# A change to a kernel

A Trainium2 kernel in raw Bass. Each change is traced through the code before it is run; then its result is given, and at the end why.

## The inputs

From the reference program:

~~~python
kernel_name = 'mk_rec_standalone_d1_rec_r8_3a41ec'
~~~

The reference program's inputs, by name, type and shape:

~~~text
r_x: float32 [512, 32, 128]
r_noise: float32 [512, 32, 8]
L0_rec_ln1_w: float32 [128]
L0_rec_ln1_b: float32 [128]
L0_rec_ln2_w: float32 [128]
L0_rec_ln2_b: float32 [128]
L0_rec_Wq: float32 [4, 128, 32]
L0_rec_Wk: float32 [4, 128, 32]
L0_rec_Wv: float32 [4, 128, 32]
L0_rec_Wo: float32 [128, 128]
L0_rec_bo: float32 [128]
L0_rec_Wr: float32 [128, 8]
L0_rec_br: float32 [8]
L0_rec_Wn: float32 [128, 8]
L0_rec_bn: float32 [8]
L0_rec_Wsk: float32 [128, 1]
L0_rec_bsk: float32 [1]
L0_rec_W1: float32 [8, 128, 512]
L0_rec_b1: float32 [8, 512]
L0_rec_W2: float32 [8, 512, 128]
L0_rec_b2: float32 [8, 128]
~~~

## The kernel

This version passes the check below. Parts that the changes do not touch are left out, as marked.

~~~python
from contextlib import ExitStack
import concourse.bass as bass
from concourse import mybir
ALU = mybir.AluOpType
ACT = mybir.ActivationFunctionType
AX = mybir.AxisListType
F32 = mybir.dt.float32
F32R = mybir.dt.float32r
BF16 = mybir.dt.bfloat16
U32 = mybir.dt.uint32
P = 128
EPS = 1e-5
NEG = -1e30
def wait(eng, sem, value):
    if not (isinstance(value, int) and value <= 0):
        eng.wait_ge(sem, value)
def build(nc, x, noise, ln1_w, ln1_b, ln2_w, ln2_b, Wq, Wk, Wv, Wo, bo, Wr, br, Wn, bn, Wsk, bsk,
          W1, b1, W2, b2, out):
    B, T, C = x.shape
    H, _, HS = Wq.shape
    E, _, HF = W1.shape
    K = 2
    N = B * T
    J = 4
    G = J * P
# ... lines 26 to 29 left out
    ER = N + G
    RW = 132
    LW = 96
    NL = 2 * E + 1
    FAR = 1 << 24
# ... lines 35 to 41 left out
    results = nc.dram_tensor("expert_results", [K * N, C], F32, kind="Internal").ap()
    results_t = results.rearrange("(k n p) c -> p k n c", k=K, p=P)
# ... lines 44 to 46 left out
    with ctx:
        def sb(name, shape, dt=F32):
            return ctx.enter_context(nc.sbuf_tensor(name, shape, dt))
        def sem(name):
            return ctx.enter_context(nc.semaphore(name))
        ident = sb("ident", [P, P])
        before = sb("before", [P, P], BF16)
        ones = sb("ones", [P, P], BF16)
        zeros = sb("zeros", [P, P])
# ... lines 56 to 69 stand in the diff
        xres = sb("xres", [P, N // P, C])
        noise_sb = sb("noise_sb", [P, N // P, E])
        gates = sb("gates", [P, N // P, K])
        keep = sb("keep", [P, N // P])
        gdiff = sb("gdiff", [P, N // P])
        gexp = sb("gexp", [P, N // P])
# ... lines 76 to 82 stand in the diff
        log_var = sb("log_var", [P, 2, J])
        rstd0 = sb("rstd0", [P, 2, J])
        newt_a = sb("newt_a", [P, 2, J])
# ... lines 86 to 88 left out
        z1 = sb("z1", [P, 2, J, C])
        z2 = sb("z2", [P, 2, J, C])
        hT = sb("hT", [C, G])
# ... lines 92 to 98 stand in the diff
        psum_row = sb("psum_row", [P, H, J])
        prec = sb("prec", [P, H, J])
        pn = sb("pn", [P, H, J, T])
# ... lines 102 to 108 stand in the diff
        spl = sb("spl", [P, J, E])
        nsp = sb("nsp", [P, J, E])
        noisy = sb("noisy", [P, J, E])
# ... lines 112 to 123 stand in the diff
        blocks_of = sb("blocks_of", [P, E])
        over = sb("over", [P, E, NG])
        steps512 = sb("steps512", [P, NG])
        below = sb("below", [P, E, E])
# ... lines 128 to 140 left out
        fill_u = sb("fill_u", [P, E], U32)
        region_no = sb("region_no", [P, E])
        count = sb("count", [P, E])
# ... lines 144 to 157 left out
        yT = sb("yT", [C, G])
        yin = [hhi[:, 0:K], hhi[:, K:2 * K], hlo[:, 0:K], hlo[:, K:2 * K]]
        yin = [y.rearrange("p k (j c) -> p k j c", c=C).bitcast(F32) for y in yin]
# ... lines 161 to 164 left out
        ps = ctx.enter_context(nc.psum_tensor("ps", [P, 8, 512], F32))
        s_x_in0 = sem("x_in0")
        s_x_in1 = sem("x_in1")
        s_consts_in = sem("consts_in")
        s_biases_in = sem("biases_in")
        s_ident_set = sem("ident_set")
# ... lines 171 to 176 stand in the diff
        s_raw_in = sem("raw_in")
        s_cut_high = sem("cut_high")
# ... lines 179 to 184 left out
        s_pay_zeroed = sem("pay_zeroed")
# ... lines 186 to 188 left out
        s_z1 = sem("z1_made")
# ... lines 190 to 194 left out
        s_k_made = sem("k_made")
        s_k_copied = sem("k_copied")
# ... lines 197 to 203 stand in the diff
        s_p_sum = sem("p_sum")
        s_p_inv = sem("p_inv")
        s_p_norm = sem("p_norm")
        s_pT_made = sem("pT_made")
        s_o_made = sem("o_made")
# ... lines 209 to 219 stand in the diff
        s_token_next = sem("token_next")
        s_pay_made = sem("pay_made")
# ... lines 222 to 224 left out
        s_table = sem("table")
        s_fill_u = sem("fill_u")
# ... lines 227 to 270 left out
        e_in = [s_e_in0, s_e_in1, s_e_in2, s_e_in3]
        res_out = [s_res_out0, s_res_out1, s_res_out2, s_res_out3]
# ... lines 273 to 279 stand in the diff
        pay_u = pay[:].bitcast(U32)
        blank_u = blank[:].bitcast(U32)
# ... lines 282 to 289 left out
        def blocks(eng, body):
            eng.wait_ge(s_table, TABLE)
# ... lines 292 to 299 left out
        def tiles(a, n):
            return a[:, bass.ds(n * J, J), :]
# ... lines 302 to 311 left out
        def apart(eng, *waits):
            known = [(q, v if isinstance(v, int) else eng.to_reg(v)) for q, v in waits]
            if not all(isinstance(v, int) for _, v in known):
                eng.wait_ge(s_pool_consts, 1)
            for q, v in known:
                wait(eng, q, v)
        def live(n):
            return not isinstance(n, int) or 0 <= n < NG
# ... lines 320 to 324 left out
        def upto(n):
            return min(n, NG) if isinstance(n, int) else n
        block = ctx.enter_context(nc.Block())
        @block.sync
        def _(sp):
            def load_x(n, par):
                apart(sp, (s_z1, n - 1))
                sp.dma_start(tiles(xres, n), xt[:, bass.ds(n * J, J), :]).then_inc(x_in[par], 16)
            def zero_results(n):
                sp.dma_start(results[bass.ds(n * K * G, K * G), :].rearrange("(p r) c -> p r c", p=P),
                             zeros[:].unsqueeze(1).to_broadcast([P, K * J, C])).then_inc(s_results_zeroed, 16)
            load_x(0, 0)
            load_x(1, 1)
            sp.dma_start(norm1[:, 0:1], ln1_w.unsqueeze(1)).then_inc(s_consts_in, 16)
            sp.dma_start(norm1[:, 1:2], ln1_b.unsqueeze(1)).then_inc(s_consts_in, 16)
            sp.dma_start(norm2[:, 0:1], ln2_w.unsqueeze(1)).then_inc(s_consts_in, 16)
            sp.dma_start(norm2[:, 1:2], ln2_b.unsqueeze(1)).then_inc(s_consts_in, 16)
# ... lines 342 to 344 left out
            sp.dma_start(wo[:], Wo).then_inc(s_consts_in, 16)
            sp.wait_ge(s_router_zeroed, 1)
# ... lines 347 to 356 stand in the diff
                load_x(n, 0)
                zero_results(n)
# ... lines 359 to 362 left out
            with nc.allow_non_contiguous_dma(reason="a few KB of biases"):
                for e in range(E):
                    sp.dma_start(bias_t[:, e, 0:CH], b1[e].rearrange("(k p) -> p k", p=P)).then_inc(s_biases_in, 16)
                    sp.dma_start(bias_t[:, e, CH:CH + 1], b2[e].unsqueeze(1)).then_inc(s_biases_in, 16)
            sp.wait_ge(s_biases_in, 16 * (4 + 2 * E))
            with nc.allow_non_contiguous_dma(reason="a few KB of biases"):
# ... lines 369 to 376 left out
            sp.wait_ge(s_fill_u, 1)
# ... lines 378 to 384 left out
            sp.wait_ge(s_table, TABLE)
# ... lines 386 to 388 left out
            def load_block(i, slot):
# ... lines 390 to 396 left out
                sp.dma_start(w1x[:, slot].bitcast(F32), wsplit1[bass.ds(at, P), :]).then_inc(w1_in[slot], 16)
                sp.dma_start(w2x[:, slot].bitcast(F32), wsplit2[bass.ds(at, P), :]).then_inc(w2_in[slot], 16)
# ... lines 399 to 401 left out
            def load_results(n, slot):
                apart(sp, (s_f_made, n - 3))
                for k in range(K):
                    sp.dma_start(yin[slot][:, k], results_t[:, k, bass.ds(n * J, J), :]).then_inc(f_in[slot], 16)
# ... lines 406 to 411 left out
        def _(pe):
            def transposes(to, of, ready):
                for j in range(J):
                    m = nc.tensor.transpose(to[:, j * P:(j + 1) * P], of[:, j], ident[:])
                m.then_inc(ready, 1)
            def keep_clock(times):
                for _ in range(times):
                    nc.tensor.matmul(ps[:, 0, 2 * P:4 * P], ones[:], filler[:], start=True, stop=True)
            def step(t, par):
                odd = 1 - par
                n = t
# ... lines 423 to 437 stand in the diff
                if live(n):
                    pe.wait_ge(s_z1, n + 1)
                    wait(pe, s_x1_made, n - 2)
                    transposes(ps[:, 4, :], z1[:, odd], s_z1T_made)
                n = t + 1
                if live(n):
                    pe.wait_ge(s_hT_made, n + 1)
                    nc.tensor.matmul(ps[:, 4, :], wq[:].rearrange("c h s -> c (h s)"), hT[:],
                                     start=True, stop=True).then_inc(s_q_made, 1)
                    wait(pe, s_nT_made, n - 3)
                    nc.tensor.matmul(ps[:, 6, :], wk[:].rearrange("c h s -> c (h s)"), hT[:],
                                     start=True, stop=True).then_inc(s_k_made, 1)
# ... lines 450 to 456 stand in the diff
                                m = nc.tensor.matmul(ps[h * HS:(h + 1) * HS, b, P + j * T:P + (j + 1) * T],
                                                     v_sb[b * T:(b + 1) * T, odd, j, h * HS:(h + 1) * HS],
                                                     pT[b * T:(b + 1) * T, odd, h, j, :], start=True, stop=True,
                                                     tile_position=(b * T, h * HS))
# ... lines 461 to 475 stand in the diff
                if live(n):
                    pe.wait_ge(s_z2, n + 1)
                    wait(pe, s_k_copied, upto(n + 4))
                    transposes(ps[:, 6, :], z2[:, par], s_z2T_made)
                n = t + 1
                if live(n):
                    wait(pe, s_v_copied, n)
                    for j in range(J):
                        m = nc.tensor.matmul(ps[:, 5, j * P:(j + 1) * P], hT[:, j * P:(j + 1) * P],
                                             wv[:].rearrange("c h s -> c (h s)"), start=True, stop=True)
                    m.then_inc(s_v_made, 1)
                n = t - 1
# ... lines 488 to 507 stand in the diff
                wait(pe, s_x32_made, i)
                transposes(ps[:, 5, :], xg[slot][:, :, 0:C], s_xgT_made)
            def rows_out(i):
                wait(pe, s_yT_made, i + 1)
                wait(pe, s_yrow_copied, i)
                transposes(ps[:, 6, :], yT[:].rearrange("c (j p) -> c j p", j=J), s_yrow_made)
            def first_layer(i, slot, c):
# ... lines 515 to 520 left out
                wait(pe, s_h_hi, (i - 1) * CH + c + 1)
                nc.tensor.matmul(ps[:, c, :], w_hi, xhi[:, par], start=True, stop=False)
                nc.tensor.matmul(ps[:, c, :], w_hi, xlo[:, par], start=False, stop=False)
                nc.tensor.matmul(ps[:, c, :], w_lo, xhi[:, par], start=False, stop=True).then_inc(s_h_made, 1)
            def second_layer(i, slot, c):
                w_hi = w2x[:, slot, c * P:(c + 1) * P]
                w_lo = w2x[:, slot, HF + c * P:HF + (c + 1) * P]
                if c == 0:
                    pe.wait_ge(w2_in[slot], quad(i, slot, 16) + 16)
                    wait(pe, s_yT_made, i - 1)
# ... lines 531 to 534 left out
                nc.tensor.matmul(ps[:, bank, :], w_hi, hlo[:, c], start=False, stop=(c == CH - 1)).then_inc(s_y_part, 1)
# ... lines 536 to 544 left out
            pe.wait_ge(s_route, NG * ROUTE)
# ... lines 546 to 555 left out
        def _(act):
# ... lines 557 to 566 left out
            def step(t, par):
                odd = 1 - par
# ... lines 569 to 575 left out
                which = slice(0 if live(t + 2) else 1, 2 if live(t - 2) else 1)
                if live(t + 2) or live(t - 2):
                    act.wait_ge(s_norm, (t + 2) * NORM + 3)
                    nc.scalar.activation(log_var[:, which], var_eps[:, which], ACT.Ln).then_inc(s_norm_log, 1)
                    act.wait_ge(s_norm_log, t + 3)
# ... lines 581 to 587 stand in the diff
                n = t + 1
                if live(n):
                    act.wait_ge(s_z1T_made, n + 1)
                    wait(act, s_v_made, n)
                    nc.scalar.activation(hT[:], ps[:, 4, :], ACT.Identity, bias=norm1[:, 1:2],
                                         scale=norm1[:, 0:1]).then_inc(s_hT_made, 1)
                n = t - 2
                if live(n):
                    act.wait_ge(s_norm, (t + 3) * NORM)
                    wait(act, s_z2T_made, n - 1)
                    norm_rows(z2[:, par], 1, n).then_inc(s_z2, 1)
                n = t + 2
                if live(n):
                    act.wait_ge(s_norm, (t + 3) * NORM)
                    wait(act, s_z1T_made, n - 1)
                    norm_rows(z1[:, par], 0, n).then_inc(s_z1, 1)
                n = t + 1
                if live(n):
                    act.wait_ge(s_q_made, n + 1)
                    wait(act, s_s_made, n)
                    nc.scalar.activation(qT[:], ps[:, 4, :], ACT.Copy).then_inc(s_q_copied, 1)
                    act.wait_ge(s_k_made, n + 1)
                    nc.scalar.activation(kT[:], ps[:, 6, :], ACT.Copy).then_inc(s_k_copied, 1)
                n = t
                if live(n):
                    act.wait_ge(s_s_less, n + 1)
                    wait(act, s_p_norm, n)
                    nc.scalar.activation(probs[:], sc_m[:], ACT.Exp, scale=SCALE).then_inc(s_exp_made, 1)
                n = t - 1
                if live(n):
                    act.wait_ge(s_o_made, n + 1)
                    wait(act, s_wo_made, n)
# ... lines 620 to 622 left out
                if live(n):
                    act.wait_ge(s_z2T_made, n + 1)
                    wait(act, s_logits_made, n)
# ... lines 626 to 628 left out
                if live(n):
                    act.wait_ge(s_v_made, n + 1)
                    wait(act, s_o_made, n - 1)
                    nc.scalar.activation(v_sb[:, odd].rearrange("p j c -> p (j c)"), ps[:, 5, :],
                                         ACT.Copy).then_inc(s_v_copied, 1)
                n = t - 2
                if live(n):
                    wait(act, sent[par], pair(n, par, SENT))
                    nc.scalar.activation(pay[:, par, :, :, 0:C], z2[:, par].unsqueeze(1).to_broadcast([P, K, J, C]),
                                         ACT.Copy).then_inc(s_pay_made, 1)
                e = splits(t)
                if e is not None:
                    act.wait_ge(s_raw_in, 32 * (e + 1))
                    wait(act, s_cut_out, 32 * e)
                    nc.scalar.activation(wcut[:, :, 0:HF], raw, ACT.Copy).then_inc(s_cut_high, 1)
            load_raw(0)
# ... lines 645 to 650 stand in the diff
            def affine_rows(i):
                act.wait_ge(s_xgT_made, i + 1)
                wait(act, s_x_lo, i)
                nc.scalar.activation(x32[:], ps[:, 5, :], ACT.Identity, bias=norm2[:, 1:2],
                                     scale=norm2[:, 0:1]).then_inc(s_x32_made, 1)
            def experts(i, slot):
                for c in range(CH):
                    act.wait_ge(s_h_made, i * CH + c + 1)
                    wait(act, s_h_lo, i * CH + c - 1)
                    b1_c = w1x[:, slot, 2 * HF + c:2 * HF + c + 1].bitcast(F32)
                    nc.scalar.activation(h32[:, c % 2], ps[:, c, :], ACT.Relu, bias=b1_c).then_inc(s_h32_made, 1)
                    wait(act, s_y_part, (i - 1) * CH + c + 1)
                    nc.scalar.activation(hhi[:, c], ps[:, c, :], ACT.Relu, bias=b1_c).then_inc(s_h_hi, 1)
# ... lines 664 to 667 left out
            def store(n, par):
                act.wait_ge(s_f_made, n + 1)
                act.dma_start(out_t[:, bass.ds(n * J, J), :], fin[:, par]).then_inc(f_out[par], 16)
# ... lines 671 to 676 left out
        def _(dve):
            ev = nc.vector
            def step(t, par):
                odd = 1 - par
                norms = [(w, n) for w, n in ((1, t - 2), (0, t + 2)) if live(n)]
                which = slice(0 if live(t + 2) else 1, 2 if live(t - 2) else 1)
                base = (t + 2) * NORM
# ... lines 684 to 690 stand in the diff
                    if live(t + 2):
                        apart(dve, (x_in[par], pair(t + 2, par, 16) + 16))
                        wait(dve, s_z1, t + 2)
                    for w, n in norms[::-1]:
                        if w == 1:
                            apart(dve, (s_x1_made, n + 1))
                            wait(dve, s_z2, n)
                        for j in range(J):
                            m = ev.bn_stats(stats[:, w, j:j + 1], tile(xres, n, j))
                    m.then_inc(s_norm, 1)
                    apart(dve, (s_norm, base + 1))
                    for w, n in norms:
                        for j in range(J):
                            m = ev.bn_aggr(moments[:, w, j], stats[:, w, j])
                    m.then_inc(s_norm, 1)
# ... lines 706 to 723 stand in the diff
                    dve.wait_ge(s_norm, base + 4)
                    ev.scalar_tensor_tensor(newt_b[:, which], newt_a[:, which], -0.5, var_eps[:, which], ALU.mult,
                                            ALU.mult).then_inc(s_norm, 1)
                    dve.wait_ge(s_norm, base + 5)
                    ev.scalar_tensor_tensor(rstd[:, which], newt_b[:, which], 1.5, rstd0[:, which], ALU.add,
                                            ALU.mult).then_inc(s_norm, 1)
                    dve.wait_ge(s_norm, base + 6)
                    ev.scalar_tensor_tensor(shift[:, which], moments[:, which, :, 0], -1.0, rstd[:, which], ALU.mult,
                                            ALU.mult).then_inc(s_norm, 1)
# ... lines 733 to 806 stand in the diff
                    wait(dve, s_o_made, n - 1)
                    ev.transpose(pT[:, par].rearrange("p h j t -> p (h j t)"),
                                 pn[:].rearrange("p h j t -> p (h j t)")).then_inc(s_pT_made, 1)
                e = splits(t)
                if e is not None:
                    dve.wait_ge(s_cut_high, e + 1)
                    ev.tensor_tensor(wcut[:, :, HF:2 * HF], wraw[:].rearrange("p (w f) -> p w f", w=2),
                                     wcut[:, :, 0:HF].bitcast(F32), ALU.subtract).then_inc(s_cut_low, 1)
# ... lines 815 to 825 stand in the diff
            dve.wait_ge(s_table, 2)
            ev.tensor_reduce(blocks_of[:], over[:], AX.X, ALU.add).then_inc(s_table, 1)
            dve.wait_ge(s_table, 3)
            ev.tensor_tensor(ends3[:], below[:], blocks_of[:].unsqueeze(1).to_broadcast([P, E, E]),
                             ALU.mult).then_inc(s_table, 1)
            dve.wait_ge(s_table, 4)
            ev.tensor_reduce(ends[:], ends3[:], AX.X, ALU.add).then_inc(s_table, 1)
            ev.tensor_scalar(jump[:], blocks_of[:], float(-G), float(ER), ALU.mult, ALU.add).then_inc(s_table, 1)
            dve.wait_ge(s_table, 6)
            ev.tensor_tensor(past[:], ends[:].unsqueeze(1).to_broadcast([P, MG + 1, E]),
                             block_no[:].unsqueeze(2).to_broadcast([P, MG + 1, E]), ALU.is_le).then_inc(s_table, 1)
            dve.wait_ge(s_table, 7)
            ev.tensor_tensor(past_jump[:], past[:], jump[:].unsqueeze(1).to_broadcast([P, MG + 1, E]),
                             ALU.mult).then_inc(s_table, 1)
            ev.tensor_reduce(exp_f[:], past[:], AX.X, ALU.add).then_inc(s_table, 1)
            dve.wait_ge(s_table, 9)
            ev.tensor_reduce(row_part[:], past_jump[:], AX.X, ALU.add).then_inc(s_table, 1)
            ev.tensor_scalar(weights_at[:], exp_f[:], float(E - 1), float(P), ALU.min, ALU.mult).then_inc(s_table, 1)
            dve.wait_ge(s_table, 11)
            ev.scalar_tensor_tensor(rows_at[:], block_no[:], float(G), row_part[:], ALU.mult,
                                    ALU.add).then_inc(s_table, 1)
            ev.tensor_tensor(fours_used[:], fours[:], ends[:, E - 1:E].to_broadcast([P, MG // 4]),
                             ALU.is_lt).then_inc(s_table, 1)
            dve.wait_ge(s_table, 13)
            ev.tensor_reduce(fours_sum[:], fours_used[:], AX.X, ALU.add).then_inc(s_table, 1)
            dve.wait_ge(s_table, 14)
            ev.tensor_scalar(fours_sum[:], fours_sum[:], 1.0, 4.0, ALU.max, ALU.mult).then_inc(s_table, 1)
            dve.wait_ge(s_table, 15)
            ev.tensor_scalar(blocks_more[:], fours_sum[:], -4.0, None, ALU.add).then_inc(s_table, 1)
            dve.wait_ge(s_gate_exp, 1)
            ev.tensor_scalar(gden[:], gexp[:], 1.0, None, ALU.add).then_inc(s_gate, 1)
# ... lines 857 to 859 left out
            ev.tensor_tensor(gates[:, :, 0], gfirst[:], keep[:], ALU.mult).then_inc(s_gate, 1)
            ev.tensor_tensor(gsecond[:], gexp[:], gfirst[:], ALU.mult).then_inc(s_gate, 1)
            dve.wait_ge(s_gate, 4)
            ev.tensor_tensor(gates[:, :, 1], gsecond[:], keep[:], ALU.mult).then_inc(s_gate, 1)
            dve.wait_ge(s_gate, 5)
            def split_rows(i, par):
                dve.wait_ge(s_x32_made, i + 1)
                wait(dve, s_h_made, (i - 1) * CH)
                ev.tensor_copy(xhi[:, par], x32[:]).then_inc(s_x_hi, 1)
                dve.wait_ge(s_x_hi, i + 1)
                ev.tensor_tensor(xlo[:, par], x32[:], xhi[:, par].bitcast(F32), ALU.subtract).then_inc(s_x_lo, 1)
            def copy_yT(i, slot):
                dve.wait_ge(s_y_part, (i + 1) * CH)
                wait(dve, s_yrow_made, i)
                ev.tensor_scalar(yT[:], ps[:, Y_BANKS[slot % 2], :], w2x[:, slot, 2 * HF:2 * HF + 1].bitcast(F32), None,
                                 ALU.add).then_inc(s_yT_made, 1)
            def copy_rows(i, slot):
                dve.wait_ge(s_yrow_made, i + 1)
                wait(dve, res_out[slot], quad(i, slot, 16 * J))
                ev.tensor_copy(yrow[slot].rearrange("p j c -> p (j c)"), ps[:, 6, :]).then_inc(s_yrow_copied, 1)
            def keep_words(i, slot):
                dve.wait_ge(e_in[slot], quad(i, slot, 16) + 16)
                wait(dve, res_out[slot], quad(i, slot, 16 * J))
                ev.tensor_copy(words[:, slot], xg[slot][:, :, C].bitcast(U32)).then_inc(s_words_kept, 1)
            def experts(i, slot):
                par = slot % 2
                for c in range(CH):
# ... lines 887 to 889 left out
                    wait(dve, s_y_part, (i - 1) * CH + c + 1)
                    ev.tensor_tensor(hlo[:, c], h32[:, c % 2], hhi[:, c].bitcast(F32), ALU.subtract).then_inc(s_h_lo, 1)
# ... lines 892 to 902 left out
            def combine(n, slot):
                par = slot % 2
                dve.wait_ge(f_in[slot], quad(n, slot, 16 * K) + 16 * K)
                for j in range(J):
                    m = ev.scalar_tensor_tensor(half[:, par, j:j + 1], yin[slot][:, 0, j:j + 1],
                                                tile(gates, n, j)[:, 0, 0:1], tile(xres, n, j), ALU.mult, ALU.add)
                m.then_inc(s_f_half, 1)
                dve.wait_ge(s_f_half, n + 1)
                wait(dve, f_out[par], pair(n, par, 16))
                for j in range(J):
                    m = ev.scalar_tensor_tensor(fin[:, par, j:j + 1], yin[slot][:, 1, j:j + 1],
                                                tile(gates, n, j)[:, 0, 1:2], half[:, par, j:j + 1], ALU.mult, ALU.add)
# ... lines 915 to 919 left out
                    combine(n + d, d)
        @block.gpsimd
# ... lines 922 to 927 stand in the diff
            g.memset(below[:], 1.0).then_inc(s_mask_set, 1)
            g.memset(ones[:], 1.0)
# ... lines 930 to 937 stand in the diff
            g.iota(block_no[:], [[1, MG + 1]], base=0, channel_multiplier=0, allow_small_or_imprecise_dtypes=True)
            pool.wait_ge(s_ident_set, 1)
            g.affine_select(ident[:], ident[:], pattern=[[-1, P]], compare_op=ALU.not_equal, fill=1.0, base=0,
                            channel_multiplier=1)
            pool.wait_ge(s_mask_set, 3)
            g.affine_select(in_batch[:], in_batch[:], pattern=[[-T, NB], [-1, T]], compare_op=ALU.is_ge, fill=NEG,
                            base=0, channel_multiplier=1).then_inc(s_batch_mask, 1)
            pool.wait_ge(s_batch_mask, 1)
            g.affine_select(in_batch[:], in_batch[:], pattern=[[-T, NB], [0, T]], compare_op=ALU.is_ge, fill=0.0,
                            base=0, channel_multiplier=1)
            g.affine_select(before[:], before[:], pattern=[[1, P]], compare_op=ALU.is_gt, fill=0.0, base=0,
                            channel_multiplier=-1)
            g.affine_select(below[:], below[:], pattern=[[1, E], [-1, E]], compare_op=ALU.is_ge, fill=0.0, base=0,
                            channel_multiplier=0).then_inc(s_pool_consts, 1)
            g.iota(token[:], [[N, K], [P, J]], base=0, channel_multiplier=1,
                   allow_small_or_imprecise_dtypes=True).then_inc(s_token_next, 1)
            g.memset(pay[:], 0.0).then_inc(s_pay_zeroed, 1)
            g.memset(blank[:], 0.0).then_inc(s_blank_set, 1)
            pool.wait_ge(s_blank_set, 1)
# ... lines 957 to 973 stand in the diff
                                (s_token_next, n + 1))
# ... lines 975 to 981 stand in the diff
                            g.indirect_dma_start(rows, bass.IndirectOffsetOnAxis(
                                ap=rows_of[:, odd, k * J + j:k * J + j + 1], axis=0),
# ... lines 984 to 990 stand in the diff
                for j in range(J):
                    g.indirect_dma_start(results, bass.IndirectOffsetOnAxis(
                        ap=words[:, slot, j:j + 1], axis=0),
                        yrow[slot][:, j, :], None, bounds_check=K * N - 1,
# ... lines 995 to 1020 left out
~~~

## The check

Each version is built for the chip and then run in the instruction-level simulator with its race detector on. The run must end, and the outputs must be finite and agree with the reference within bounds. A version can fail by a data race, a semaphore race, a deadlock, NaN or inf, wrong values, a read of memory that it has not written, or a refusal by the build. The simulator fills memory that was never written with NaN and refuses most reads of bytes that still belong to an earlier tile.

## Change 1, to the kernel above

~~~diff
--- before.py
+++ after.py
@@ -56,14 +56,18 @@
         filler = sb("filler", [P, 2 * P], BF16)
         causal = sb("causal", [P, T])
         in_batch = sb("in_batch", [P, NB, T])
-        expert_no = sb("expert_no", [P, E])
+        expert_no = sb("expert_no", [P, E + 1])
+        ident16 = sb("ident16", [P, P], BF16)
+        mask16 = sb("mask16", [P, J, T], BF16)
+        bias_f = sb("bias_f", [P, LW + C])
+        bias_r = sb("bias_r", [P, LW + C])
+        bias_h = sb("bias_h", [P, LW + C], BF16)
+        bias3 = sb("bias3", [P, LW + C], BF16)
         wq = sb("wq", [C, H, HS])
         wk = sb("wk", [C, H, HS])
         wv = sb("wv", [C, H, HS])
         wo = sb("wo", [C, C])
         wrouter = sb("wrouter", [C, LW])
-        brouter = sb("brouter", [P, NL])
-        bo_row = sb("bo_row", [P, C])
         norm1 = sb("norm1", [C, 2])
         norm2 = sb("norm2", [C, 2])
         one = sb("one", [P, 1])
@@ -76,7 +80,7 @@
         gden = sb("gden", [P, N // P])
         gfirst = sb("gfirst", [P, N // P])
         gsecond = sb("gsecond", [P, N // P])
-        fill = sb("fill", [P, E])
+        fill = sb("fill", [P, E + 1])
         stats = sb("stats", [P, 2, J, 6])
         moments = sb("moments", [P, 2, J, 2])
         var_eps = sb("var_eps", [P, 2, J])
@@ -92,7 +96,6 @@
         qT = sb("qT", [C, G])
         kT = sb("kT", [C, G])
         v_sb = sb("v_sb", [P, 2, J, C])
-        sc = sb("sc", [P, H, J, T])
         sc_m = sb("sc_m", [P, H, J, T])
         smax = sb("smax", [P, H, J])
         probs = sb("probs", [P, H, J, T])
@@ -102,7 +105,6 @@
         pT = sb("pT", [P, 2, H, J, T])
         oT = sb("oT", [C, J, NB, T])
         nT = sb("nT", [C, G])
-        logit = sb("logit", [P, J, NL])
         nabs = sb("nabs", [P, J, E])
         nexp = sb("nexp", [P, J, E])
         nlog = sb("nlog", [P, J, E])
@@ -112,12 +114,10 @@
         top = sb("top", [P, J, 8])
         top_i = sb("top_i", [P, J, 8], U32)
         top_f = sb("top_f", [P, K, J])
-        far = sb("far", [P, J])
-        row_sum = sb("row_sum", [P, K * J])
-        hot = sb("hot", [P, K, J, E])
-        hot_any = sb("hot_any", [P, J, E], BF16)
-        rowno = sb("rowno", [P, J, E])
-        rowhot = sb("rowhot", [P, K * J, E])
+        hot = sb("hot", [P, K, J, E + 1])
+        hot_any = sb("hot_any", [P, J, E + 1], BF16)
+        rowno = sb("rowno", [P, J, E + 1])
+        rowhot = sb("rowhot", [P, K, J, E + 1])
         rows_of = sb("rows_of", [P, 2, K * J], U32)
         token = sb("token", [P, K, J])
         pay = sb("pay", [P, 2, K, J, RW])
@@ -171,6 +171,9 @@
         s_batch_mask = sem("batch_mask")
         s_causal_made = sem("causal_made")
         s_mask_set = sem("mask_set")
+        s_mask16 = sem("mask16_made")
+        s_bias_zero = sem("bias_zero")
+        s_bias_cut = sem("bias_cut")
         s_pool_consts = sem("pool_consts")
         s_router_zeroed = sem("router_zeroed")
         s_noise_in = sem("noise_in")
@@ -197,7 +200,6 @@
         s_v_made = sem("v_made")
         s_v_copied = sem("v_copied")
         s_s_made = sem("s_made")
-        s_s_masked = sem("s_masked")
         s_s_max = sem("s_max")
         s_s_less = sem("s_less")
         s_exp_made = sem("exp_made")
@@ -209,11 +211,11 @@
         s_oT_made = sem("oT_made")
         s_wo_made = sem("wo_made")
         s_x1_made = sem("x1_made")
-        s_bo_added = sem("bo_added")
         s_z2T_made = sem("z2T_made")
         s_nT_made = sem("nT_made")
         s_logits_made = sem("logits_made")
         s_route = sem("route")
+        s_noise_abs = sem("noise_abs")
         s_noise_exp = sem("noise_exp")
         s_noise_log = sem("noise_log")
         s_rank_made = sem("rank_made")
@@ -273,7 +275,9 @@
         f_in, f_out = [s_f_in0, s_f_in1, s_f_in2, s_f_in3], [s_f_out0, s_f_out1]
         Y_BANKS = (4, 7)
         NORM = 7
-        ROUTE = 18
+        ROUTE = 14
+        E1 = E + 1
+        BIAS = 6
         SENT = 16 * K * J
         CONSTS = 16 * 11
         TABLE = 16
@@ -347,10 +351,11 @@
             sp.dma_start(wrouter[:, 0:E], Wr).then_inc(s_consts_in, 16)
             sp.dma_start(wrouter[:, E:2 * E], Wn).then_inc(s_consts_in, 16)
             sp.dma_start(wrouter[:, 2 * E:NL], Wsk).then_inc(s_consts_in, 16)
-            sp.dma_start(bo_row[:], bo.partition_broadcast(P)).then_inc(s_biases_in, 16)
-            sp.dma_start(brouter[:, 0:E], br.partition_broadcast(P)).then_inc(s_biases_in, 16)
-            sp.dma_start(brouter[:, E:2 * E], bn.partition_broadcast(P)).then_inc(s_biases_in, 16)
-            sp.dma_start(brouter[:, 2 * E:NL], bsk.partition_broadcast(P)).then_inc(s_biases_in, 16)
+            sp.wait_ge(s_bias_zero, 2)
+            sp.dma_start(bias_f[:, LW:LW + C], bo.partition_broadcast(P)).then_inc(s_biases_in, 16)
+            sp.dma_start(bias_f[:, 0:E], br.partition_broadcast(P)).then_inc(s_biases_in, 16)
+            sp.dma_start(bias_f[:, E:2 * E], bn.partition_broadcast(P)).then_inc(s_biases_in, 16)
+            sp.dma_start(bias_f[:, 2 * E:NL], bsk.partition_broadcast(P)).then_inc(s_biases_in, 16)
             sp.dma_start(noise_sb[:], noise_t).then_inc(s_noise_in, 16)
             sp.wait_ge(s_zeros_set, 1)
             with sp.Fori(2, NG - 1, 2) as n:
@@ -423,15 +428,18 @@
                 if live(n):
                     apart(pe, (s_k_copied, n + 1),
                               (s_oT_made, n - 1),
-                              (s_s_masked, n))
+                              (s_s_less, n))
+                    keep_clock(8)
+                    for h in range(H):
+                        nc.tensor.matmul(ps[:, h, 0:P], ident16[:], mask16[:].rearrange("p j t -> p (j t)"),
+                                         start=True, stop=False)
                     for j in range(J):
-                        keep_clock(2)
                         for b in range(NB):
                             for h in range(H):
                                 at = slice(j * P + b * T, j * P + (b + 1) * T)
                                 m = nc.tensor.matmul(ps[b * T:(b + 1) * T, h, j * T:(j + 1) * T],
                                                      qT[h * HS:(h + 1) * HS, at], kT[h * HS:(h + 1) * HS, at],
-                                                     start=True, stop=True,
+                                                     start=False, stop=(j == J - 1),
                                                      tile_position=(h * HS, b * T))
                     m.then_inc(s_s_made, 1)
                 n = t + 1
@@ -450,7 +458,7 @@
                 n = t - 1
                 if live(n):
                     apart(pe, (s_pT_made, n + 1),
-                              (s_s_masked, upto(n + 2)))
+                              (s_s_less, upto(n + 2)))
                     for j in range(J):
                         for h in range(H):
                             for b in range(NB):
@@ -461,15 +469,15 @@
                     m.then_inc(s_o_made, 1)
                 n = t - 3
                 if live(n):
-                    pe.wait_ge(s_route, n * ROUTE + 12)
+                    pe.wait_ge(s_route, n * ROUTE + 10)
                     wait(pe, s_route, n * ROUTE)
                     for j in range(J):
-                        rank = ps[:, 7, 384 + j * E:384 + (j + 1) * E]
+                        rank = ps[:, 7, 384 + j * E1:384 + (j + 1) * E1]
                         nc.tensor.matmul(rank, before[:], hot_any[:, j, :], start=True, stop=(j == 0))
                         for i in range(j):
                             nc.tensor.matmul(rank, ones[:], hot_any[:, i, :], start=False, stop=(i == j - 1))
                     for j in range(J):
-                        m = nc.tensor.matmul(ps[:, 7, 416:416 + E], ones[:], hot_any[:, j, :],
+                        m = nc.tensor.matmul(ps[:, 7, 384 + J * E1:384 + (J + 1) * E1], ones[:], hot_any[:, j, :],
                                              start=(j == 0), stop=(j == J - 1))
                     m.then_inc(s_rank_made, 1)
                 n = t - 2
@@ -488,20 +496,28 @@
                 if live(n):
                     pe.wait_ge(s_oT_made, n + 1)
                     wait(pe, s_q_copied, upto(n + 3))
+                    nc.tensor.matmul(ps[:, 4, :].rearrange("p (j c) -> p j c", j=J), ones[:],
+                                     bias3[:, LW:LW + C].unsqueeze(1).to_broadcast([P, J, C]),
+                                     start=True, stop=False)
                     for j in range(J):
                         m = nc.tensor.matmul(ps[:, 4, j * P:(j + 1) * P], oT[:, j].rearrange("c b t -> c (b t)"),
-                                             wo[:], start=True, stop=True)
+                                             wo[:], start=False, stop=(j == J - 1))
                     m.then_inc(s_wo_made, 1)
                 n = t - 2
                 if live(n):
                     pe.wait_ge(s_nT_made, n + 1)
                     wait(pe, s_route, n * ROUTE)
+                    nc.tensor.matmul(ps[:, 7, 0:J * LW].rearrange("p (j l) -> p j l", j=J), ones[:],
+                                     bias3[:, 0:LW].unsqueeze(1).to_broadcast([P, J, LW]),
+                                     start=True, stop=False)
                     for j in range(J):
                         m = nc.tensor.matmul(ps[:, 7, j * LW:(j + 1) * LW], nT[:, j * P:(j + 1) * P], wrouter[:],
-                                             start=True, stop=True)
+                                             start=False, stop=(j == J - 1))
                     m.then_inc(s_logits_made, 1)
             pe.wait_ge(s_pool_consts, 1)
             pe.wait_ge(s_consts_in, CONSTS)
+            pe.wait_ge(s_mask16, 2)
+            pe.wait_ge(s_bias_cut, BIAS)
             pipeline(nc.tensor, step)
             def rows_in(i, slot):
                 pe.wait_ge(e_in[slot], quad(i, slot, 16) + 16)
@@ -581,7 +597,10 @@
                     nc.scalar.activation(rstd0[:, which], log_var[:, which], ACT.Exp, scale=-0.5).then_inc(s_norm_r0, 1)
                 n = t - 3
                 if live(n):
-                    act.wait_ge(s_route, n * ROUTE + 2)
+                    act.wait_ge(s_logits_made, n + 1)
+                    logit = ps[:, 7, 0:J * LW].rearrange("p (j l) -> p j l", j=J)
+                    nc.scalar.activation(nabs[:], logit[:, :, E:2 * E], ACT.Abs).then_inc(s_noise_abs, 1)
+                    act.wait_ge(s_noise_abs, n + 1)
                     nc.scalar.activation(nexp[:], nabs[:], ACT.Exp, scale=-1.0).then_inc(s_noise_exp, 1)
                     act.wait_ge(s_noise_exp, n + 1)
                     nc.scalar.activation(nlog[:], nexp[:], ACT.Ln, bias=one[:]).then_inc(s_noise_log, 1)
@@ -645,6 +664,7 @@
             nc.scalar.preload_act_table_set("natural_log_exp_and_others")
             act.wait_ge(s_consts_in, CONSTS)
             act.wait_ge(s_pool_consts, 1)
+            act.wait_ge(s_pay_zeroed, 1)
             pipeline(nc.scalar, step)
             act.wait_ge(s_route, NG * ROUTE)
             nc.scalar.activation(gexp[:], gdiff[:], ACT.Exp).then_inc(s_gate_exp, 1)
@@ -684,7 +704,6 @@
                 n = t - 2
                 if live(n):
                     dve.wait_ge(s_wo_made, n + 1)
-                    dve.wait_ge(s_bo_added, n + 1)
                     ev.tensor_tensor(tiles(xres, n), ps[:, 4, :].rearrange("p (j c) -> p j c", j=J), tiles(xres, n),
                                      ALU.add).then_inc(s_x1_made, 1)
                 if norms:
@@ -706,18 +725,12 @@
                 n = t - 3
                 if live(n):
                     dve.wait_ge(s_logits_made, n + 1)
-                    ev.tensor_tensor(logit[:], ps[:, 7, 0:J * LW].rearrange("p (j l) -> p j l", j=J)[:, :, 0:NL],
-                                     brouter[:].unsqueeze(1).to_broadcast([P, J, NL]), ALU.add).then_inc(s_route, 1)
+                    logit = ps[:, 7, 0:J * LW].rearrange("p (j l) -> p j l", j=J)
+                    ev.tensor_scalar(keep[:, bass.ds(n * J, J)], logit[:, :, 2 * E], 0.0, None,
+                                     ALU.is_le).then_inc(s_route, 1)
                 if norms:
                     dve.wait_ge(s_norm, base + 2)
                     ev.tensor_scalar(var_eps[:, which], moments[:, which, :, 1], EPS, None, ALU.add).then_inc(s_norm, 1)
-                n = t - 3
-                if live(n):
-                    dve.wait_ge(s_route, n * ROUTE + 1)
-                    zn = logit[:, :, E:2 * E]
-                    ev.scalar_tensor_tensor(nabs[:], zn, -1.0, zn, ALU.mult, ALU.max).then_inc(s_route, 1)
-                    ev.tensor_scalar(keep[:, bass.ds(n * J, J)], logit[:, :, 2 * E], 0.0, None,
-                                     ALU.is_le).then_inc(s_route, 1)
                 if norms:
                     dve.wait_ge(s_norm_r0, t + 3)
                     ev.tensor_tensor(newt_a[:, which], rstd0[:, which], rstd0[:, which], ALU.mult).then_inc(s_norm, 1)
@@ -733,74 +746,70 @@
                 n = t
                 if live(n):
                     dve.wait_ge(s_s_made, n + 1)
-                    ev.tensor_tensor(sc[:], ps[:, 0:H, 0:P].rearrange("p h (j u) -> p h j u", u=T),
-                                     causal[:].unsqueeze(1).unsqueeze(1).to_broadcast([P, H, J, T]),
-                                     ALU.add).then_inc(s_s_masked, 1)
-                    dve.wait_ge(s_s_masked, n + 1)
-                    ev.tensor_reduce(smax[:], sc[:], AX.X, ALU.max).then_inc(s_s_max, 1)
+                    sc = ps[:, 0:H, 0:P].rearrange("p h (j u) -> p h j u", u=T)
+                    ev.tensor_reduce(smax[:], sc, AX.X, ALU.max).then_inc(s_s_max, 1)
                     dve.wait_ge(s_s_max, n + 1)
                     wait(dve, s_exp_made, n)
-                    ev.tensor_tensor(sc_m[:], sc[:], smax[:].unsqueeze(3).to_broadcast([P, H, J, T]),
+                    ev.tensor_tensor(sc_m[:], sc, smax[:].unsqueeze(3).to_broadcast([P, H, J, T]),
                                      ALU.subtract).then_inc(s_s_less, 1)
                 n = t - 3
                 if live(n):
-                    zn = logit[:, :, E:2 * E]
+                    logit = ps[:, 7, 0:J * LW].rearrange("p (j l) -> p j l", j=J)
                     dve.wait_ge(s_noise_log, n + 1)
                     if isinstance(n, int) and n == 0:
                         dve.wait_ge(s_noise_in, 16)
-                    ev.scalar_tensor_tensor(spl[:], zn, 0.0, nlog[:], ALU.max, ALU.add).then_inc(s_route, 1)
-                    dve.wait_ge(s_route, n * ROUTE + 4)
+                    ev.scalar_tensor_tensor(spl[:], logit[:, :, E:2 * E], 0.0, nlog[:], ALU.max,
+                                            ALU.add).then_inc(s_route, 1)
+                    dve.wait_ge(s_route, n * ROUTE + 2)
                     ev.tensor_tensor(nsp[:], spl[:], tiles(noise_sb, n), ALU.mult).then_inc(s_route, 1)
-                    dve.wait_ge(s_route, n * ROUTE + 5)
+                    dve.wait_ge(s_route, n * ROUTE + 3)
                     ev.tensor_tensor(noisy[:], nsp[:], logit[:, :, 0:E], ALU.add).then_inc(s_route, 1)
-                    apart(dve, (s_route, n * ROUTE + 6))
+                    apart(dve, (s_route, n * ROUTE + 4))
                     for j in range(J):
                         m = ev.max(top[:, j], noisy[:, j])
                     m.then_inc(s_route, 1)
-                    apart(dve, (s_route, n * ROUTE + 7))
+                    apart(dve, (s_route, n * ROUTE + 5))
                     for j in range(J):
                         m = ev.max_index(top_i[:, j], top[:, j], noisy[:, j])
                     m.then_inc(s_route, 1)
                     ev.tensor_tensor(gdiff[:, bass.ds(n * J, J)], top[:, :, 1], top[:, :, 0],
                                      ALU.subtract).then_inc(s_route, 1)
-                    dve.wait_ge(s_route, n * ROUTE + 8)
+                    dve.wait_ge(s_route, n * ROUTE + 6)
                     ev.scalar_tensor_tensor(top_f[:], top_i[:, :, 0:K].rearrange("p j k -> p k j"), 1.0,
                                             keep[:, bass.ds(n * J, J)].unsqueeze(1).to_broadcast([P, K, J]),
                                             ALU.add, ALU.mult).then_inc(s_route, 1)
-                    dve.wait_ge(s_route, n * ROUTE + 10)
+                    dve.wait_ge(s_route, n * ROUTE + 8)
                     ev.tensor_tensor(hot[:].rearrange("p k j e -> p (k j) e"),
-                                     top_f[:].rearrange("p k j -> p (k j)").unsqueeze(2).to_broadcast([P, K * J, E]),
-                                     expert_no[:].unsqueeze(1).to_broadcast([P, K * J, E]),
+                                     top_f[:].rearrange("p k j -> p (k j)").unsqueeze(2).to_broadcast([P, K * J, E1]),
+                                     expert_no[:].unsqueeze(1).to_broadcast([P, K * J, E1]),
                                      ALU.is_equal).then_inc(s_route, 1)
-                    dve.wait_ge(s_route, n * ROUTE + 11)
+                    dve.wait_ge(s_route, n * ROUTE + 9)
                     wait(dve, s_rank_made, n)
                     ev.tensor_tensor(hot_any[:], hot[:, 0], hot[:, 1], ALU.add).then_inc(s_route, 1)
-                    ev.tensor_scalar(far[:], keep[:, bass.ds(n * J, J)], -float(FAR), float(FAR), ALU.mult,
-                                     ALU.add).then_inc(s_route, 1)
                 n = t
                 if live(n):
                     dve.wait_ge(s_exp_made, n + 1)
                     ev.tensor_reduce(psum_row[:], probs[:], AX.X, ALU.add).then_inc(s_p_sum, 1)
                     dve.wait_ge(s_p_sum, n + 1)
-                    wait(dve, s_p_norm, n)
                     ev.reciprocal(prec[:], psum_row[:]).then_inc(s_p_inv, 1)
+                    dve.wait_ge(s_p_inv, n + 1)
+                    ev.tensor_tensor(pn[:], probs[:], prec[:].unsqueeze(3).to_broadcast([P, H, J, T]),
+                                     ALU.mult).then_inc(s_p_norm, 1)
                 n = t - 3
                 if live(n):
                     dve.wait_ge(s_rank_made, n + 1)
-                    ev.tensor_tensor(rowno[:], ps[:, 7, 384:384 + J * E].rearrange("p (j e) -> p j e", e=E),
-                                     fill[:].unsqueeze(1).to_broadcast([P, J, E]), ALU.add).then_inc(s_route, 1)
-                    dve.wait_ge(s_route, n * ROUTE + 14)
-                    for k in range(K):
-                        m = ev.tensor_tensor(rowhot[:, k * J:(k + 1) * J], hot[:, k], rowno[:], ALU.mult)
-                    m.then_inc(s_route, 1)
-                    ev.tensor_tensor(fill[:], fill[:], ps[:, 7, 416:416 + E], ALU.add).then_inc(s_route, 1)
-                    dve.wait_ge(s_route, n * ROUTE + 15)
-                    ev.tensor_reduce(row_sum[:], rowhot[:], AX.X, ALU.add).then_inc(s_route, 1)
-                    dve.wait_ge(s_route, n * ROUTE + 17)
+                    ev.tensor_tensor(rowno[:], ps[:, 7, 384:384 + J * E1].rearrange("p (j e) -> p j e", e=E1),
+                                     fill[:].unsqueeze(1).to_broadcast([P, J, E1]), ALU.add).then_inc(s_route, 1)
+                    dve.wait_ge(s_route, n * ROUTE + 11)
+                    ev.tensor_tensor(rowhot[:], hot[:], rowno[:].unsqueeze(1).to_broadcast([P, K, J, E1]),
+                                     ALU.mult).then_inc(s_route, 1)
+                    ev.tensor_tensor(fill[:], fill[:], ps[:, 7, 384 + J * E1:384 + (J + 1) * E1],
+                                     ALU.add).then_inc(s_route, 1)
+                    dve.wait_ge(s_route, n * ROUTE + 12)
                     wait(dve, sent[odd], pair(n, odd, SENT))
-                    ev.tensor_tensor(rows_of[:, odd].rearrange("p (k j) -> p k j", k=K),
-                                     row_sum[:].rearrange("p (k j) -> p k j", k=K),
-                                     far[:].unsqueeze(1).to_broadcast([P, K, J]), ALU.add).then_inc(s_route, 1)
+                    with nc.allow_low_precision(reason="whole numbers below 2**24 + 1"):
+                        ev.tensor_reduce(rows_of[:, odd].rearrange("p (k j) -> p k j", k=K), rowhot[:], AX.X,
+                                         ALU.add).then_inc(s_route, 1)
                 n = t
                 if live(n):
                     dve.wait_ge(s_p_norm, n + 1)
@@ -815,11 +824,22 @@
             dve.wait_ge(s_pool_consts, 1)
             ev.tensor_reduce(causal[:], in_batch[:].rearrange("p b u -> p u b"), AX.X, ALU.add).then_inc(s_causal_made, 1)
             dve.wait_ge(s_causal_made, 1)
+            ev.tensor_copy(mask16[:], causal[:].unsqueeze(1).to_broadcast([P, J, T])).then_inc(s_mask16, 1)
+            ev.tensor_copy(ident16[:], ident[:]).then_inc(s_mask16, 1)
             dve.wait_ge(s_biases_in, 16 * 4)
+            ev.tensor_copy(bias_h[:], bias_f[:]).then_inc(s_bias_cut, 1)
+            dve.wait_ge(s_bias_cut, 1)
+            ev.tensor_copy(bias3[0:1], bias_h[0:1]).then_inc(s_bias_cut, 1)
+            ev.tensor_tensor(bias_r[:], bias_f[:], bias_h[:], ALU.subtract).then_inc(s_bias_cut, 1)
+            dve.wait_ge(s_bias_cut, 3)
+            ev.tensor_copy(bias_h[:], bias_r[:]).then_inc(s_bias_cut, 1)
+            dve.wait_ge(s_bias_cut, 4)
+            ev.tensor_copy(bias3[32:33], bias_h[32:33]).then_inc(s_bias_cut, 1)
+            ev.tensor_tensor(bias3[64:65], bias_r[64:65], bias_h[64:65], ALU.subtract).then_inc(s_bias_cut, 1)
             pipeline(nc.vector, step)
             dve.wait_ge(s_route, NG * ROUTE)
-            ev.tensor_copy(fill_u[:], fill[:]).then_inc(s_fill_u, 1)
-            ev.tensor_tensor(count[:], fill[:], region_no[:], ALU.subtract).then_inc(s_table, 1)
+            ev.tensor_copy(fill_u[:], fill[:, 1:E1]).then_inc(s_fill_u, 1)
+            ev.tensor_tensor(count[:], fill[:, 1:E1], region_no[:], ALU.subtract).then_inc(s_table, 1)
             dve.wait_ge(s_table, 1)
             ev.tensor_tensor(over[:], count[:].unsqueeze(2).to_broadcast([P, E, NG]),
                              steps512[:].unsqueeze(1).to_broadcast([P, E, NG]), ALU.is_gt).then_inc(s_table, 1)
@@ -922,6 +942,8 @@
         def _(pool):
             g = nc.gpsimd
             g.memset(wrouter[:], 0.0).then_inc(s_router_zeroed, 1)
+            g.memset(bias_f[:], 0.0).then_inc(s_bias_zero, 1)
+            g.memset(bias3[:], 0.0).then_inc(s_bias_zero, 1)
             g.memset(ident[:], 0.0).then_inc(s_ident_set, 1)
             g.memset(in_batch[:], 0.0).then_inc(s_mask_set, 1)
             g.memset(before[:], 1.0).then_inc(s_mask_set, 1)
@@ -930,8 +952,9 @@
             g.memset(one[:], 1.0)
             g.memset(filler[:], 1.0)
             g.memset(zeros[:], 0.0).then_inc(s_zeros_set, 1)
-            g.iota(expert_no[:], [[1, E]], base=1, channel_multiplier=0, allow_small_or_imprecise_dtypes=True)
-            g.iota(fill[:], [[ER, E]], base=0, channel_multiplier=0, allow_small_or_imprecise_dtypes=True)
+            g.iota(expert_no[:], [[1, E1]], base=0, channel_multiplier=0, allow_small_or_imprecise_dtypes=True)
+            g.iota(fill[:, 1:E1], [[ER, E]], base=0, channel_multiplier=0, allow_small_or_imprecise_dtypes=True)
+            g.memset(fill[:, 0:1], float(FAR))
             g.iota(region_no[:], [[ER, E]], base=0, channel_multiplier=0, allow_small_or_imprecise_dtypes=True)
             g.iota(steps512[:], [[G, NG]], base=0, channel_multiplier=0, allow_small_or_imprecise_dtypes=True)
             g.iota(fours[:], [[4, MG // 4]], base=0, channel_multiplier=0, allow_small_or_imprecise_dtypes=True)
@@ -957,17 +980,6 @@
             g.iota(blank_u[:, :, C:C + 1], [[0, J]], base=FAR, channel_multiplier=0).then_inc(s_blank_word, 1)
             def step(t, par):
                 odd = 1 - par
-                n = t + 2
-                if live(n):
-                    apart(pool, (s_z1, n + 1))
-                    g.tensor_tensor(tiles(xres, n), tiles(xres, n), bo_row[:].unsqueeze(1).to_broadcast([P, J, C]),
-                                    ALU.add).then_inc(s_bo_added, 1)
-                n = t
-                if live(n):
-                    apart(pool, (s_p_inv, n + 1),
-                                (s_pT_made, n))
-                    g.tensor_tensor(pn[:], probs[:], prec[:].unsqueeze(3).to_broadcast([P, H, J, T]),
-                                    ALU.mult).then_inc(s_p_norm, 1)
                 n = t - 3
                 if live(n):
                     apart(pool, (sent[odd], pair(n, odd, SENT)),
@@ -975,7 +987,7 @@
                     g.tensor_copy(pay_u[:, odd, :, :, C], token[:]).then_inc(s_word_made, 1)
                     apart(pool, (s_word_made, n + 1))
                     g.tensor_scalar(token[:], token[:], float(G), None, ALU.add).then_inc(s_token_next, 1)
-                    apart(pool, (s_route, n * ROUTE + 18),
+                    apart(pool, (s_route, n * ROUTE + ROUTE),
                                 (s_pay_made, n + 1))
                     for k in range(K):
                         for j in range(J):
@@ -984,7 +996,6 @@
                                 pay[:, odd, k, j, :], None, bounds_check=E * ER - 1,
                                 oob_is_err=False).then_inc(sent[odd], 16)
             pool.wait_ge(s_pay_zeroed, 1)
-            pool.wait_ge(s_biases_in, 16 * 4)
             pipeline(nc.gpsimd, step)
             def scatter(i, slot):
                 apart(pool, (s_yrow_copied, i + 1))
~~~

### Trace

1. Hunks in order.
- Buffers: `expert_no`, `fill`, `hot`, `hot_any`, `rowno`, `rowhot` get E+1 columns. New are `ident16`, `mask16`, `bias_f/r/h`, `bias3`. Removed are `sc`, `logit`, `brouter`, `bo_row`, `far`, `row_sum`.
- Semaphores: `s_mask16`, `s_bias_zero`, `s_bias_cut`, `s_noise_abs` added; `s_s_masked`, `s_bo_added` removed. ROUTE 18 to 14, BIAS 6.
- SP: biases go into `bias_f` after `s_bias_zero` 2.
- PE scores: mask matmul seeds banks 0..H-1, `keep_clock(8)` moved ahead, waits use `s_s_less`.
- PE O matmuls: wait on `s_s_less`.
- PE rank: bank 7 columns with stride E1.
- PE wo (bank 4) and logits (bank 7): bias seed matmul first.
- ACT: Abs reads bank 7; new wait on `s_pay_zeroed`.
- DVE: `keep`, `spl`, `noisy` read bank 7; `smax`, `sc_m` read banks 0..H-1; `pn` moves here; `rows_of` comes from a reduce; prologue builds `mask16`, `ident16`, `bias3`.
- Pool: memsets, iotas; bo add and `pn` blocks removed.

2. Route counter. DVE increments per group: keep 1, spl 2, nsp 3, noisy 4, max 5, max_index 6, gdiff 7, top_f 8, hot 9, hot_any 10, rowno 11, rowhot 12, fill 13, rows_of 14. That equals ROUTE. PE's `n * ROUTE + 10` names `hot_any`, Pool's `n * ROUTE + ROUTE` names `rows_of`. The DVE waits 2, 3, 4, 5, 6, 8, 9, 11, 12 each name the producer of the next read. For n=0, 1 and NG-1 the totals are 14, 28 and NG·14, matching `NG * ROUTE`. Every wait is reachable.

3. Bias prologue. `s_bias_cut` is incremented by bias_h 1, bias3[0:1] 2, bias_r 3, bias_h 4, bias3[32:33] 5, bias3[64:65] 6, equal to BIAS. The rewrite of `bias_h` waits for 3, after both readers. `bias_f` and `bias3` are zeroed on Pool; SP waits `s_bias_zero` 2 before its DMAs, and DVE waits `s_biases_in` 64, so the memsets come first. Columns NL..LW of `bias_f` hold zero, not NaN. `ones` times `bias3` sums partitions 0, 32 and 64: high, middle and low parts. The last subtract has both inputs starting at partition 64. Could later DMAs on `s_biases_in` fill the count of 64? That wait value is unchanged, and the later bias DMAs follow lines 359 to 362, which are left out.

4. Score accumulation. From the old `416 = 384 + J*E`, E is 8, E1 is 9. `keep_clock(8)` writes bank 0 columns 256..512 with start=True, all before the seed. The seed for head h clears the bits of bank h and sets columns 0..128 on all four quadrants. The Trainium skill, PSUM, states that a matmul without the first flag adds where the bit is set; each (j, b, h) matmul therefore adds once to the mask. NEG of -1e30 is representable in bf16. `mask16` and `ident16` are written before `pe.wait_ge(s_mask16, 2)`. Values hold.

5. Score banks against readers. The last DVE read of banks 0..H-1 is now `sc_m`, which increments `s_s_less`. PE waits `(s_s_less, n)` before `keep_clock` and the seeds, and `upto(n + 2)` before the O matmuls of group t-1, which for t=1 is 2: the `sc_m` of group 1. That depends on `s_s_made` 2, issued earlier on PE, and `s_exp_made` 1. No cycle forms. `(s_oT_made, n - 1)` still covers ACT's read of the O columns.

6. Bank 4 and bank 7 seeds. The wo seed writes 512 columns, one bank, after `s_q_copied`; four start=False matmuls add. The logits seed covers columns 0..384 after `s_route` reaches `n * ROUTE`, the end of group n-1. Rank uses 384..420 and the total 420..429, inside 512 and apart from the logits. The rank matmuls clear bank 7's bits only after route 10, when `noisy` has read the logits.

7. Readers of bank 7 after the logits. Before the change only DVE read this bank, the logits through the `logit` add, and ACT read `nabs` in SBUF after `s_route`. Now ACT runs `act.wait_ge(s_logits_made, n + 1)` and then `activation(nabs[:], logit[:, :, E:2 * E], ACT.Abs)`. DVE runs `dve.wait_ge(s_logits_made, n + 1)` and then `tensor_scalar(keep[...], logit[:, :, 2 * E], ...)`. Both cover all 128 partitions of bank 7. Does anything order them?

8. First trip, t=3, n=0. ACT ahead of the Abs: wait `s_norm` at `(t + 2) * NORM + 3` = 38, Ln, wait `s_norm_log`, then `rstd0`. DVE with base = 35: bn_stats gives 36, bn_aggr 37, then the `keep` read of bank 7, then `dve.wait_ge(s_norm, base + 2)` and `var_eps`, which gives 38. So `keep` is issued on DVE before the instruction whose increment ACT waits on. The Trainium skill, PSUM, gives the VectorE queue as strict FIFO and says an increment attached to an engine instruction fires on its completion; it does not state outright that `keep` has finished when `var_eps` has. The order rests on that FIFO, and it is present while norms are live.

9. Last trips. Norms are live for t-2 < NG, that is t ≤ NG+1. Group n = NG-1 is routed at t = NG+2, where `live(t + 2)` and `live(t - 2)` are both false: t-2 = NG. ACT then skips the `s_norm` waits and DVE skips `var_eps`. ACT's preceding waits come from step NG+1, among them `s_norm` at the end of that step's norms, `s_z2T_made`, `sent[par]`. All are met before the logits of group NG-1 exist, so none follows DVE's `keep` of that group. Both engines are released by the same increment, `s_logits_made` reaching NG, and both read bank 7 next with no semaphore between them. Whether `pipeline` runs t = NG+2 is in left-out lines, but the wait for `NG * ROUTE` requires it.

10. Is read against read a fault? The Trainium skill, PSUM, states that a ScalarE read with a VectorE read on one bank and quadrant collides, on disjoint columns too. Columns 8..16 and column 16 of each 96-wide row share bank 7 and all quadrants. This is an unordered bank conflict on the last group.

11. Remaining places. `spl` waits `s_noise_log`, which follows the Abs through ACT's chain. The next `nabs` write follows the Exp that read it, through `s_noise_exp`. The `pn` move drops `(s_pT_made, n)` and `wait(dve, s_p_norm, n)`; the previous transpose of `pn` is on DVE itself, and ACT's `probs` write still waits `s_p_norm`. A same-engine write after read remains without its own wait, a possible second report. Skipped tokens have `top_f` 0, hit column 0 and get FAR plus a rank; even rounded it exceeds `bounds_check`. The reduce into U32 sits under `allow_low_precision`. `spl`, `noisy` and `sc_m` each take one PSUM input. SBUF shrinks, since `sc` (H·J·T floats) goes.

12. Weighing. Counters, accumulation bits and initial writes close, and no cycle appears. The build is expected to accept the kernel. The Abs on ACT and the `keep` on DVE read bank 7 with no ordering at t = NG+2 on every schedule, which ranks above the possible `pn` hazard. The forecast is a race report for a PSUM bank conflict.

Verdict before the run: it fails with a data race (chance of passing: 30 in 100).

### Result

The version failed with a data race.

~~~text
PsumBankConflict: PSUM bank conflict (core 0): Activation READ(ps) and the earlier DVE READ(ps) both use PSUM bank 7, partitions 0-31, and nothing orders them: the earlier instruction is DVE instruction #1554 and engine Activation is only synchronized with DVE instructions through #1553.
Prior Instruction I-5317 : DVE TensorScalarPtr wait:S[logits_made]>=32 out=[dt.float32@keep_set+124:[[128, 128], [1, 4]]] in=[dt.float32@ps_set+3600:[[4096, 128], [96, 4]], 0] op0=AluOpType.is_le reverse0=False op1=AluOpType.bypass reverse1=False apply_transpose=False is_tensor_scalar_addr=False is_scalar_tensor_tensor=False is_tensor_tensor_scan=False negate_second_output=False  update:S[route]++1
Current Instruction I-3898 : ACT Activation wait:S[logits_made]>=32 out=[dt.float32@nabs_set:[[32, 128], [1, 32]]] in=[dt.float32@ps_set+3592:[[4096, 128], [96, 4], [1, 8]], 0, 1, 0] func=ActivationFunctionType.Abs  update:S[noise_abs]++1
~~~

## Trying a fix

Steps 9 and 10 found this: DVE #1554 is the `keep` read and I-3898 the Abs read of bank 7; both wait only for `logits_made>=32`, and Activation knows DVE through #1553. A repair can put Abs after `keep`, whose increment reaches `n * ROUTE + 1`.

~~~diff
--- before.py
+++ after.py
@@ -600,4 +600,5 @@
                     act.wait_ge(s_logits_made, n + 1)
                     logit = ps[:, 7, 0:J * LW].rearrange("p (j l) -> p j l", j=J)
+                    act.wait_ge(s_route, n * ROUTE + 1)
                     nc.scalar.activation(nabs[:], logit[:, :, E:2 * E], ACT.Abs).then_inc(s_noise_abs, 1)
                     act.wait_ge(s_noise_abs, n + 1)
~~~

The wait names the completion of `keep` in every trip. The next route increment, `spl`, waits for `s_noise_log`, so it follows the Abs and cannot fill the count early. `keep` needs only logits and earlier-step work, so no cycle forms. Later rank and logits writes wait for DVE's routing. The remaining risk is a second fault hidden behind this one, such as the accumulated mask, the bias seeds or the row numbers; none is evident in the printed lines. Chance of passing: 82 in 100.

The patched version passed the check.

The run confirms that the fault is gone and that the added wait causes no deadlock and hides no second fault that the check reports; the patched version was not run on a chip. The patch cures the fault: `act.wait_ge(s_route, n * ROUTE + 1)` puts the Abs behind `keep` for each group. It gives up no part of the change: ACT still reads the logits straight from PSUM, and the overlap that it rules out is the fault itself. No other place to mend shows in the printed lines.

## Why change 1 failed

The rule is the one cited in step 10: two engines may not touch one bank and quadrant at once, reads against reads included. Before the change, `act.wait_ge(s_route, n * ROUTE + 2)` put ACT's noise work behind DVE's, and that work read only SBUF.

A chip would be harmed when the reads overlap: the page cited in step 10 reports status 1004 and wrong read data.

The trace in hindsight. Step 9 decided it, by the right cause; the message fixes NG at 32. It rested on left-out `pipeline` and `pair`. Its claim that all of ACT's earlier waits are met before the last logits exist is not shown for `sent[par]`: no printed wait puts that count ahead of the logits. The conclusion stands, since none of those waits depends on the last `keep`.

Step 4's statement that -1e30 is representable in bf16 is false as written: the value is in bf16's range and is rounded. The rounded value still serves as a mask.

Step 11's "SBUF shrinks" is false: with H = 4, T = 32 and C = 128, 3296 bytes per partition are added and 2948 removed.

Step 8's doubt is settled for the checker only: it counts DVE instructions in order, and no earlier group was reported.

The `pn` write of step 11 stands unchanged in the patched version and drew no report; `dve.wait_ge(s_p_inv, n + 1)`, raised after the earlier transpose, likely covers it. Step 3's `s_biases_in` question is answered by printed lines: the first `load_x(n, 0)` of SP's loop waits for `s_z1` to reach 1. That needs norm work which DVE issues only after its wait for 64, so the later bias DMAs are ordered after that wait.

To carry over. When a change makes a second engine read a PSUM bank in a quadrant that another engine reads, find the wait that orders the two readers, and check it on the first and last pipeline steps, where a wait inside a `live(...)` block for another group is skipped.
